# A change to a kernel

A Trainium2 kernel in raw Bass. Each change is traced through the code before it is run; then its result is given, and at the end why.

## The inputs

The reference program's inputs, by name, type and shape:

~~~text
x: float32 [8, 1024, 512]
condB_zX: float32 [8]
condB_zY: float32 [8]
condB_zR: float32 [8]
itok_B_0_2: int32 [8]
itok_B_0_7: int32 [8]
itok_B_0_6: int32 [8]
L1_cond_W1: float32 [512, 128]
L1_cond_b1: float32 [128]
L1_cond_v: float32 [128]
L2_cond_weight: float32 [8, 512, 512]
L2_cond_bias: float32 [8, 512]
L3_cond_down_w: float32 [8, 512, 128]
L3_cond_down_b: float32 [8, 128]
L3_cond_up_w: float32 [8, 128, 512]
L3_cond_up_b: float32 [8, 512]
L3_cond_ln_g: float32 [8, 512]
L3_cond_ln_b: float32 [8, 512]
~~~

## The kernel

This version passes the check below. Parts that the changes do not touch are left out, as marked.

~~~python
from contextlib import ExitStack
import numpy as np
import concourse.bass as bass
from concourse import mybir
F32 = mybir.dt.float32
F32R = mybir.dt.float32r
I32 = mybir.dt.int32
ALU = mybir.AluOpType
ACT = mybir.ActivationFunctionType
AX = mybir.AxisListType
P = 128
BIG = -1.0e30
EPS = 1e-5
TABLE = 4
Z_X, Z_Y, CENTRE, MINUS_R = range(TABLE)
# ... lines 16 to 30 left out
def build(nc, x, condB_zX, condB_zY, condB_zR, itok_B_0_2, itok_B_0_7, itok_B_0_6,
          L1_W1, L1_b1, L1_v, L2_w, L2_b, L3_dw, L3_db, L3_uw, L3_ub, L3_g, L3_b, out):
    B, S, D = x.shape
    A = L1_W1.shape[1]
    NJ = S // P
    KD = D // P
# ... lines 37 to 44 left out
    with ExitStack() as ctx:
# ... lines 46 to 71 left out
        x2f = sb("x2f", [P, 2, S])
        x1, x1t, x2h, x2l = [], [], [], []
        for q in range(2):
            with nc.sbuf_tensor(f"x1t{q}", [P, KD, S], F32) as a:
                x1t.append(a)
            x2l.append(sb(f"x2l{q}", [P, KD, S], F32R))
            with nc.sbuf_tensor(f"x1{q}", [P, KD, NJ, P], F32) as a:
                x1.append(a)
            x2h.append(sb(f"x2h{q}", [P, KD, S], F32R))
# ... lines 81 to 99 left out
        zf = x2f[:, 0, :]
# ... lines 101 to 112 left out
        square0 = x2f[:, :, :].rearrange("p i (j d) -> p i j d", j=2)
# ... lines 114 to 211 left out
        x2h_ready = sem("x2h_ready")
        x2l_ready = sem("x2l_ready")
# ... lines 214 to 401 left out
        def _(pool):
# ... lines 403 to 463 left out
            def start_sum(n):
                pool.wait_ge(row_loaded, 48 * n + 48)
                row = start_row[:, n % 2, :]
                pool.tensor_tensor(row, row, up_row[:, :], ALU.add).then_inc(start_ready, 1)
            def rest_difference(n):
                pool.wait_ge(row_loaded, 48 * n + 48)
                row = rest_row[:, n % 2, :]
                pool.tensor_tensor(row, row, up_row[:, :], ALU.subtract).then_inc(rest_ready, 1)
            def root(b, t):
                r = t % OB
                pool.wait_ge(ve_ready, NJ * b + t + 1)
                pool.tensor_tensor(rstd[:, r:r + 1], ve[:, r:r + 1], minus_half[:, :],
                                   ALU.pow).then_inc(rstd_ready, 1)
            def finish(b, t):
                pool.wait_ge(scaled, NJ * b + t + 1)
                pool.wait_ge(base_stored[t % XB], 16 * (NJ // XB * b + t // XB) + 32)
                pool.dma_start(out[bass.ds(b, 1), blk(t), :].rearrange("b p d -> p (b d)"),
                               o_sb[:, t % OB, :], accum_op=ALU.add).then_inc(stored[t % OB], 16)
            def rest_up(n, q):
                pool.wait_ge(wuh_ready, n + 1)
                pool.tensor_tensor(wul[:, q, :], wu[:, :], wuh[:, q, :].bitcast(F32),
                                   ALU.subtract).then_inc(wul_ready, 1)
            def rest_x2(n, q, k):
                pool.wait_ge(x2h_ready, KD * n + k + 1)
                pool.wait_ge(x2s, NG * (KD * n + k + 1))
                pool.tensor_tensor(x2l[q][:, k, :], x2f[:, k % 2, :], x2h[q][:, k, :].bitcast(F32),
                                   ALU.subtract).then_inc(x2l_ready, 1)
            def opening():
                constants()
                open_slots()
            def first():
                rest_difference(0)
                add_below(1, 0)
                add_below(1, 1)
                left_and_right(1, 0)
                left_and_right(1, 1)
                add_below(1, 2)
                add_below(1, 3)
                left_and_right(1, 2)
                start_sum(0)
# ... lines 504 to 510 stand in the diff
            def steady(b, n, m, q):
                if m is not None:
                    left_and_right(m, 0)
                    add_below(m, 0)
                    add_below(m, 1)
                root(b, 1)
                finish(b, 0)
                if m is not None:
                    left_and_right(m, 1)
                rest_up(n, q)
                root(b, 2)
                rest_difference(n)
                if m is not None:
                    add_below(m, 2)
                start_sum(n)
                root(b, 3)
                finish(b, 1)
                rest_x2(n, q, 0)
                if m is not None:
                    add_below(m, 3)
                finish(b, 2)
                root(b, 4)
                rest_x2(n, q, 1)
                if m is not None:
                    left_and_right(m, 2)
                rest_x2(n, q, 2)
                root(b, 5)
                rest_x2(n, q, 3)
                finish(b, 3)
                finish(b, 5)
                finish(b, 4)
                if m is not None:
# ... lines 543 to 565 left out
        def _(pe):
# ... lines 567 to 592 left out
            def spread_scalars():
                pe.wait_ge(scalars_in, 16 * SCALAR_DMAS)
                pe.wait_ge(ones_made, 1)
                mm(scalars, ones[0:1, :], raw3[0:1, :, :].rearrange("p q b -> p (q b)"), start=True, stop=True
                   ).then_inc(scalars_ps, 1)
            def sum_sides(t):
                pe.wait_ge(rows_seeded, t + 1)
                if t == 0:
                    pe.wait_ge(sides_made, 1)
                mm(row_ps[t], sides, xn[:, t // 2, t % 2, 1:D + 1], start=False, stop=False, skip_group_check=True)
            def sum_ends(t):
                if t == 0:
                    pe.wait_ge(ends_ready, 1)
                    pe.wait_ge(edges_split, 2)
                mm(row_ps[t], ends[:, t, :], edge_parts, start=False, stop=True, skip_group_check=True
                   ).then_inc(rows_summed, 1)
# ... lines 609 to 630 left out
            def down_through_w(n):
                pe.wait_ge(wn_ready, n + 1)
                pe.wait_ge(wt_loaded, 48 * n + 48)
                pe.wait_ge(th_ready, 2 * n + 2)
                if n == 0:
                    pe.wait_ge(sb_read, 2)
                for hb in range(KD):
                    for ob in range(KD):
                        ins = mm(v_bank(n)[:, blk(hb)], wn[:, ob, blk(hb)], wd[:, ob, :],
                                 start=ob == 0, stop=ob == KD - 1)
                ins.then_inc(v_ps, 1)
                pe.wait_ge(down_b_made, KD * n + KD)
                mm(bz_bank(n), down_b[:, :], ones[:, 0:1], start=True, stop=True).then_inc(bz_ps, 1)
# ... lines 644 to 659 left out
            def transpose_first_w(hb):
                pe.wait_ge(wn_ready, 1)
                pe.wait_ge(rows_taken, NJ)
                if hb == 3:
                    pe.wait_ge(wtl_ready, 1)
                for ob in range(KD):
                    ins = pe.transpose(w0_ps[hb][:, blk(ob)], wn[:, ob, blk(hb)], ident[:, :])
                ins.then_inc(wt_ps, 1)
            def clear_banks():
                pe.wait_ge(wtl_ready, 4)
                for t in range(YB):
                    ins = mm(ys[t][:, :], ends[0:1, 3, :], zh[0:1, 0:D], start=True, stop=True)
                ins.then_inc(banks_cleared, 1)
            def transpose_p(n, h):
                pe.wait_ge(pn_ready, 2 * n + h + 1)
                if n:
                    pe.wait_ge(vl_ready, n + 1)
                    pe.wait_ge(bz_ready, n + 1)
                for j in range(4 * h, 4 * h + 4):
                    ins = pe.transpose(pair_a[:, blk(j)], pn[:, blk(j)], ident[:, :])
                ins.then_inc(pt_ps, 1)
# ... lines 681 to 707 left out
            def adapter_down(n, q):
                pe.wait_ge(x2s, KD * NG * n + 3 * NG)
                pe.wait_ge(vl_ready, n + 1)
                for h, ks in ((0, (0, 1)), (1, (0, 1)), (0, (2,)), (1, (2,)), (0, (3,)), (1, (3,))):
                    for k in ks:
                        if h == 0:
                            pe.wait_ge(x2l_ready, KD * n + k + 1)
                        ins = split_product(pair_a[:, half(h)], (
                            (vh[:, k, :], x2h[q][:, k, half(h)]), (vl[:, k, :], x2h[q][:, k, half(h)]),
                            (vh[:, k, :], x2l[q][:, k, half(h)])), k == 0, k == KD - 1)
                    if k == KD - 1:
                        ins.then_inc(z_ps, 1)
            def linear(b, q, t):
                y = bank(b, t)
                pe.wait_ge(y_seeded, NJ * b + t + 1)
                for k in range(KD):
                    if t == 0 and (k != 1 or b == 0):
                        pe.wait_ge(wtl_ready, w_parts(b) + ((1, 1, 2, 3) if b else (1, 2, 3, 4))[k])
                    ins = split_product(y[:, :], (
                        (x2h[q][:, k, blk(t)], wth[:, k, :]), (x2h[q][:, k, blk(t)], wtl[:, k, :]),
                        (x2l[q][:, k, blk(t)], wth[:, k, :])), False, k == KD - 1)
                ins.then_inc(y_ps, 1)
            def adapter_up(b, q, t):
                y = bank(b, t)
                pe.wait_ge(x3_ready, NJ * b + t + 1)
                if t == 0:
                    pe.wait_ge(wul_ready, b + 1)
                if t % (NJ // 2) == 0:
                    pe.wait_ge(zl_ready, 2 * b + t // (NJ // 2) + 1)
                ins = split_product(y[:, :], (
                    (zh[:, blk(t)], wuh[:, q, :]), (zh[:, blk(t)], wul[:, q, :]),
                    (zl[:, blk(t)], wuh[:, q, :])), False, True)
                ins.then_inc(u_ps, 1)
            def opening():
                fill(ys[0][:, :])
                keep_warm()
                spread_scalars()
                fill(ys[1][:, :])
                fill(ys[2][:, :])
                fill(cbank)
                sum_sides(0)
                keep_warm()
                sum_sides(1)
                sum_ends(0)
                sum_sides(2)
                sum_ends(1)
                sum_sides(3)
                sum_ends(2)
                sum_ends(3)
                transpose_x1(0, 0, 0)
                sum_sides(4)
                sum_ends(4)
                transpose_x1(0, 0, 1)
                sum_sides(5)
                sum_ends(5)
                sum_sides(6)
                sum_ends(6)
                sum_sides(7)
                sum_ends(7)
                transpose_x1(0, 0, 2)
                transpose_x1(0, 0, 3)
                score_hidden(0, 0, 0)
                score_hidden(0, 0, 1)
                spread_scores(0, 0)
                spread_scores(0, 1)
                transpose_first_w(0)
                transpose_first_w(1)
                scores_by_row(0)
                transpose_first_w(2)
                block_sums(0)
                down_through_w(0)
# ... lines 779 to 786 stand in the diff
                pool_blocks(0, 0, 1, (0, 1))
                pool_blocks(0, 0, 1, (2,))
                pool_blocks(0, 0, 2, (0, 1))
                pool_blocks(0, 0, 2, (2,))
                pool_blocks(0, 0, 3, (0, 1))
                pool_blocks(0, 0, 3, (2,))
                clear_banks()
                adapter_down(0, 0)
                linear(0, 0, 0)
                transpose_x1(1, 1, 0)
                transpose_x1(1, 1, 1)
                linear(0, 0, 1)
                score_hidden(1, 1, 0)
                transpose_x1(1, 1, 2)
                transpose_x1(1, 1, 3)
                adapter_up(0, 0, 0)
                adapter_up(0, 0, 1)
                score_hidden(1, 1, 1)
                spread_scores(1, 0)
                spread_scores(1, 1)
                scores_by_row(1)
                linear(0, 0, 2)
                block_sums(1)
                down_through_w(1)
                adapter_up(0, 0, 2)
                linear(0, 0, 3)
                transpose_p(1, 0)
            def steady(b, n, m, q):
                transpose_alpha(n)
                transpose_p(n, 1)
                adapter_up(b, 1 - q, 3)
                pool_blocks(n, q, 0, (0,))
                pool_blocks(n, q, 0, (1,))
                pool_blocks(n, q, 0, (2,))
                pool_blocks(n, q, 1, (0, 1))
                pool_blocks(n, q, 1, (2,))
                linear(b, 1 - q, 4)
                pool_blocks(n, q, 2, (0, 1))
                pool_blocks(n, q, 2, (2,))
                adapter_up(b, 1 - q, 4)
                linear(b, 1 - q, 5)
                pool_blocks(n, q, 3, (0, 1))
                pool_blocks(n, q, 3, (2,))
                linear(b, 1 - q, 6)
                adapter_up(b, 1 - q, 5)
                linear(b, 1 - q, 7)
                transpose_w(n, 0)
                adapter_up(b, 1 - q, 6)
                adapter_down(n, q)
                adapter_up(b, 1 - q, 7)
                transpose_w(n, 1)
                if m is not None:
                    transpose_x1(m, 1 - q, 0)
                transpose_w(n, 2)
                linear(n, q, 0)
                if m is not None:
                    transpose_x1(m, 1 - q, 1)
                linear(n, q, 1)
                if m is not None:
                    score_hidden(m, 1 - q, 0)
                    transpose_x1(m, 1 - q, 2)
# ... lines 848 to 855 left out
                linear(n, q, 2)
                if m is not None:
                    block_sums(m)
                    down_through_w(m)
                linear(n, q, 3)
# ... lines 861 to 863 left out
            def last():
                linear(LAST, 1, 4)
                adapter_up(LAST, 1, 3)
                linear(LAST, 1, 5)
                adapter_up(LAST, 1, 4)
                linear(LAST, 1, 6)
                adapter_up(LAST, 1, 5)
                adapter_up(LAST, 1, 6)
                linear(LAST, 1, 7)
# ... lines 873 to 875 left out
        def _(act):
            def copy(dst, src):
                return act.activation(dst, src, ACT.Identity)
            def reflect(m, c):
                act.wait_ge(x_loaded[c], 16 * m + 16)
                copy(xn[:, c, :, 0:D + 2:D + 1], xn[:, c, :, 2:D:D - 3]).then_inc(halo, 1)
            def scale_rows(m, c):
                act.wait_ge(below_added[c], 16 * BELOW_DMAS[c] * m)
                act.activation(xu[:, c, :, :], xu[:, c, :, :], ACT.Identity,
                               scale=scalar(Z_Y, m)).then_inc(scaled_rows, 1)
# ... lines 886 to 894 left out
            def scale_edges():
# ... lines 896 to 898 left out
                act.activation(edges_y, edges, ACT.Identity, scale=zy).then_inc(edges_scaled, 1)
                act.activation(edge_parts[0:EDGE, :], edges, ACT.Identity, scale=zy).then_inc(edges_split, 1)
# ... lines 901 to 904 left out
            def seed_rows(c):
# ... lines 906 to 909 left out
                for j in range(2):
                    act.activation(row_ps[2 * c + j], xd[:, c % 2, j, :], ACT.Identity,
                                   scale=scalar(Z_X, 0)).then_inc(rows_seeded, 1)
            def centre(m, c):
                act.wait_ge(around, NC * (m - 1) + c + 1)
                act.activation(xd[:, c % 2, :, :], xn[:, c, :, 1:D + 1], ACT.Identity,
                               bias=scalar(CENTRE, m), scale=scalar(MINUS_R, m)
                               ).then_inc(c_done, 1)
# ... lines 918 to 923 left out
            def hidden(n, h):
                wait_past(act, p_mm, KD * n)
                act.wait_ge(h_ps, 2 * n + h + 1)
                act.activation(th[:, half(h)], hidden_ps[h], ACT.Tanh,
                               bias=b1_col[:, 0:1]).then_inc(th_ready, 1)
# ... lines 929 to 938 left out
            def round_v(n):
                act.wait_ge(v_ps, n + 1)
                wait_past(act, z_ps, 2 * n)
                copy(vh[:, :, :], v_bank(n).rearrange("p (k q) -> p k q", k=KD)
                     ).then_inc(vh_ready, 1)
# ... lines 944 to 966 left out
            def round_x2(n, q, k):
                act.wait_ge(x2s, NG * (KD * n + k + 1))
                copy(x2h[q][:, k, :], x2f[:, k % 2, :]).then_inc(x2h_ready, 1)
# ... lines 970 to 973 left out
                act.activation(zf[:, half(h)], pair_a[:, half(h)], ACT.Relu,
                               bias=bz[:, 0:1]).then_inc(zf_ready, 1)
                act.activation(zh[:, half(h)], pair_a[:, half(h)], ACT.Relu,
                               bias=bz[:, 0:1]).then_inc(zf_ready, 1)
            def seed(b, t):
                act.wait_ge(start_ready, b + 1)
                if NJ * b + t < YB:
                    act.wait_ge(banks_cleared, 1)
                else:
                    act.wait_ge(y_free, NJ * b + t - YB + 1)
                copy(bank(b, t)[:, :], start_row[:, b % 2, :]).then_inc(y_seeded, 1)
            def scale(b, t):
                o = o_sb[:, t % OB, :]
                act.wait_ge(rstd_ready, NJ * b + t + 1)
                act.wait_ge(y_free, NJ * b + t + 1)
                act.activation(o, o, ACT.Identity, scale=rstd[:, t % OB:t % OB + 1]).then_inc(scaled, 1)
            def store_base(b, t):
                act.wait_ge(x3_ready, NJ * b + t + 1)
                act.dma_start(out[bass.ds(b, 1), blk(t), :].rearrange("b p d -> p (b d)"),
                              x3[:, t % XB, :]).then_inc(base_stored[t % XB], 16)
            def store_last(t):
                act.wait_ge(last_sum, t - FIRST_LAST + 1)
                act.dma_start(out[LAST:LAST + 1, blk(t), :].rearrange("b p d -> p (b d)"),
                              o_sb[:, t % OB, :]).then_inc(last_stored[t % OB], 16)
            def opening():
                load_scalars()
                load_edges()
                reflect(0, 0)
                square(0)
                square(1)
                seed_rows(0)
                reflect(0, 1)
                scale_edges()
                reflect(0, 2)
                seed_rows(1)
                seed_rows(2)
                reflect(0, 3)
                square(2)
                seed_rows(3)
                square(3)
                keep_x1t(0, 0, 0)
                keep_x1t(0, 0, 1)
                keep_x1t(0, 0, 2)
                keep_x1t(0, 0, 3)
                hidden(0, 0)
                hidden(0, 1)
                round_up(0, 0)
                round_first_w(0)
                round_first_w(1)
                round_first_w(2)
            def first():
                reflect(1, 0)
                reflect(1, 1)
                small_exps(0)
                row_exps(0)
                scale_rows(1, 0)
                round_v(0)
                scale_rows(1, 1)
                reflect(1, 2)
                centre(1, 0)
                keep_p(0, 0)
                keep_p(0, 1)
                keep_alpha(0)
                round_first_w(3)
                round_x2(0, 0, 0)
                round_x2(0, 0, 1)
                round_x2(0, 0, 2)
                round_x2(0, 0, 3)
                scale_rows(1, 2)
                centre(1, 1)
                reflect(1, 3)
                seed(0, 0)
                seed(0, 1)
                adapter_relu(0, 0)
                scale_rows(1, 3)
                adapter_relu(0, 1)
                seed(0, 2)
                centre(1, 2)
                keep_x1t(1, 1, 0)
                keep_x1t(1, 1, 1)
                centre(1, 3)
                round_up(1, 1)
                keep_x1t(1, 1, 2)
                keep_x1t(1, 1, 3)
                store_base(0, 1)
                hidden(1, 0)
                scale(0, 0)
                seed(0, 3)
                hidden(1, 1)
                store_base(0, 0)
            def steady(b, n, m, q):
                if m is not None:
                    reflect(m, 0)
                small_exps(n)
                if m is not None:
                    reflect(m, 1)
                row_exps(n)
                round_v(n)
                keep_p(n, 0)
                store_base(b, 2)
                keep_alpha(n)
                keep_p(n, 1)
                seed(b, 4)
                scale(b, 1)
                if m is not None:
                    reflect(m, 2)
                    scale_rows(m, 0)
                store_base(b, 3)
                round_x2(n, q, 0)
                if m is not None:
                    centre(m, 0)
                seed(b, 5)
                round_x2(n, q, 1)
                seed(b, 6)
                scale(b, 2)
                scale(b, 3)
                if m is not None:
                    scale_rows(m, 1)
                store_base(b, 4)
                if m is not None:
                    scale_rows(m, 2)
                scale(b, 4)
                seed(b, 7)
                store_base(b, 5)
                round_x2(n, q, 2)
                if m is not None:
                    scale_rows(m, 3)
                round_x2(n, q, 3)
                round_w(n, 0)
                if m is not None:
                    centre(m, 1)
                scale(b, 5)
                seed(n, 0)
                adapter_relu(n, 0)
                if m is not None:
                    reflect(m, 3)
# ... lines 1110 to 1112 left out
                seed(n, 1)
                store_base(b, 6)
                store_base(b, 7)
                if m is not None:
                    centre(m, 2)
                    keep_x1t(m, 1 - q, 0)
                    keep_x1t(m, 1 - q, 1)
                scale(b, 6)
                if m is not None:
                    centre(m, 3)
                    keep_x1t(m, 1 - q, 2)
                    keep_x1t(m, 1 - q, 3)
                seed(n, 2)
                store_base(n, 0)
                scale(b, 7)
                if m is not None:
                    hidden(m, 0)
                store_base(n, 1)
                scale(n, 0)
                if m is not None:
                    round_up(m, 1 - q)
                    hidden(m, 1)
                seed(n, 3)
            def last():
                seed(LAST, 4)
                seed(LAST, 5)
                scale(LAST, 1)
                seed(LAST, 6)
                store_last(3)
                seed(LAST, 7)
# ... lines 1143 to 1153 left out
        def _(dve):
# ... lines 1155 to 1166 left out
            def write_table():
# ... lines 1168 to 1176 left out
                centre = table[:, CENTRE, :]
                link(dve.tensor_scalar(centre, zx, -2.0, 1.0, ALU.mult, ALU.add))
                link(dve.scalar_tensor_tensor(out=centre, in0=zy, scalar=-2.0, in1=centre,
                                              op0=ALU.mult, op1=ALU.add))
                dve.tensor_tensor(centre, centre, zr, ALU.add).then_inc(table_made, 1)
# ... lines 1182 to 1188 left out
            def make_ends():
                dve.wait_ge(ends_made, 1)
                dve.tensor_copy(ends, ends_f).then_inc(ends_ready, 1)
            def split_edges():
                dve.wait_ge(edges_scaled, 1)
                dve.wait_ge(edges_split, 1)
                dve.tensor_tensor(edge_parts[EDGE:2 * EDGE, :], edges_y, edge_parts[0:EDGE, :].bitcast(F32),
                                  ALU.subtract).then_inc(edges_split, 1)
            def add_sides(c):
                dve.wait_ge(halo, c + 1)
                wait_past(dve, rows_seeded, 2 * c - 2)
                dve.tensor_tensor(xd[:, c % 2, :, :], xn[:, c, :, 0:D], xn[:, c, :, 2:D + 2],
                                  ALU.add).then_inc(sides_added, 1)
            def add_around(m, c):
                dve.wait_ge(scaled_rows, NC * (m - 1) + c + 1)
                dve.wait_ge(pool_a, NC * (m - 1) + c + 1)
                dve.scalar_tensor_tensor(out=xu[:, c, :, :], in0=xd[:, c % 2, :, :], scalar=scalar(Z_X, m),
                                         in1=xu[:, c, :, :], op0=ALU.mult, op1=ALU.add
                                         ).then_inc(around, 1)
# ... lines 1208 to 1218 left out
            def times_x(m, c):
                dve.wait_ge(c_done, NC * (m - 1) + c + 1)
                dve.tensor_tensor(xd[:, c % 2, :, :], xd[:, c % 2, :, :], xn[:, c, :, 1:D + 1],
                                  ALU.mult).then_inc(own_done, 1)
            def diffuse(m, q, c):
                dve.wait_ge(own_done, NC * (m - 1) + c + 1)
                wait_past(dve, y_ps, NJ * (m - 2) + 2 * c + 2)
                dve.tensor_tensor(x1[q][:, :, 2 * c:2 * c + 2, :].rearrange("p k j i -> p j k i"),
                                  xd[:, c % 2, :, :].rearrange("p j (k i) -> p j k i", i=P),
                                  xu[:, c, :, :].rearrange("p j (k i) -> p j k i", i=P),
                                  ALU.add).then_inc(l0_done, 1)
            def add_identity(n):
                if n == 0:
                    dve.wait_ge(const_made, 1)
                dve.wait_ge(wn_loaded, 16 * n + 16)
                ident_all = ident[:, :].rearrange("p (o h) -> p o h", o=1).to_broadcast([P, KD, P])
                dve.tensor_tensor(w_diagonal, w_diagonal, ident_all, ALU.add).then_inc(wn_ready, 1)
            def weigh_down(n):
                dve.wait_ge(wt_loaded, 48 * n + 48)
                wait_past(dve, bz_ps, n)
                dve.tensor_scalar(down_b[:, :], wd[:, 0, :], b_col[:, 0:1], None, ALU.mult).then_inc(down_b_made, 1)
                for ob in range(1, KD):
                    dve.wait_ge(down_b_made, KD * n + ob)
                    dve.scalar_tensor_tensor(out=down_b[:, :], in0=wd[:, ob, :], scalar=b_col[:, ob:ob + 1],
                                             in1=down_b[:, :], op0=ALU.mult, op1=ALU.add).then_inc(down_b_made, 1)
# ... lines 1244 to 1255 left out
            def maxima(n):
# ... lines 1257 to 1265 left out
                front.mark(dve.tensor_tensor(ARG[:, 0:NJ], SN, MI, ALU.subtract))
# ... lines 1267 to 1269 left out
                front.mark(dve.tensor_tensor(by_j(ARG[:, NJ:NJ + NB]), by_j(KM), mcar_all, ALU.subtract))
# ... lines 1271 to 1273 left out
                dve.tensor_tensor(ARG[:, NJ + NB:], MCAR, M, ALU.subtract).then_inc(arg_ready, 1)
            def rest_v(n):
                dve.wait_ge(vh_ready, n + 1)
                dve.tensor_tensor(vl[:, :, :], v_bank(n).rearrange("p (k q) -> p k q", k=KD),
                                  vh[:, :, :].bitcast(F32), ALU.subtract).then_inc(vl_ready, 1)
            def block_weights(n):
                dve.wait_ge(g_ps, n + 1)
                dve.wait_ge(ex_ready, n + 1)
                front.mark(dve.tensor_tensor(prod[:, 0, :, :], ZG.rearrange("p (o i) -> p o i", o=1
                                             ).to_broadcast([P, NJ, NJ]), by_j(KAP), ALU.mult))
                front.wait(dve, n)
                dve.tensor_reduce(CC[:, 0:NJ], prod[:, 0, :, :], AX.X, ALU.add).then_inc(cc_ready, 1)
# ... lines 1286 to 1304 left out
            def adapter_bias(n):
                dve.wait_ge(wt_loaded, 48 * n + 48)
                dve.wait_ge(bz_ps, n + 1)
                wait_past(dve, zf_ready, 4 * n)
                dve.tensor_tensor(bz[:, :], bz_bank(n), bd_col[:, :], ALU.add).then_inc(bz_ready, 1)
            def rest_w(n, part):
                lo, hi = W_PARTS[part][0], W_PARTS[part][-1] + 1
                dve.wait_ge(wth_ready, w_parts(n) + part + 1)
                dve.tensor_tensor(wtl[:, lo:hi, :], w_ps[part].rearrange("p (k q) -> p k q", k=hi - lo),
                                  wth[:, lo:hi, :].bitcast(F32), ALU.subtract).then_inc(wtl_ready, 1)
            def rest_first_w(hb):
                dve.wait_ge(wth_ready, hb + 1)
                dve.tensor_tensor(wtl[:, hb, :], w0_ps[hb][:, :], wth[:, hb, :].bitcast(F32),
                                  ALU.subtract).then_inc(wtl_ready, 1)
            def carry_products(n, k):
                dve.wait_ge(p_mm, KD * n + k + 1)
                for g, (j0, j1) in enumerate(GROUPS):
                    sums = front_ps[:, GROUP_BANK[k % 2][g], 0:(j1 - j0) * (P + 1)].rearrange(
                        "p (o i c) -> p o i c", o=1, c=P + 1)[:, :, :, P]
                    ins = dve.tensor_tensor(prod[:, k % 2, :, j0:j1], sums.to_broadcast([P, NJ, j1 - j0]),
                                            by_j(KAP)[:, :, j0:j1], ALU.mult)
                ins.then_inc(products_made, 1)
            def carry(k):
                return CC[:, (k + 1) * NJ:(k + 2) * NJ]
            def carry_sums(n, k):
                dve.wait_ge(products_made, KD * n + k + 1)
                dve.tensor_reduce(carry(k), prod[:, k % 2, :, :], AX.X, ALU.add).then_inc(carry_made, 1)
            def add_carry(n, k, g):
                if g == GROUP_ORDER[0]:
                    wait_past(dve, x2h_ready, KD * n + k - 1)
                    wait_past(dve, x2l_ready, KD * n + k - 1)
                    if k == 0:
                        dve.wait_ge(alb_ready, n + 1)
                        wait_past(dve, zl_ready, 2 * n)
                    dve.wait_ge(carry_made, KD * n + k + 1)
                j0, j1 = GROUPS[g]
                for j in range(j0, j1):
                    o = (j - j0) * (P + 1)
                    ins = dve.scalar_tensor_tensor(
# ... lines 1344 to 1349 stand in the diff
                                  ALU.subtract).then_inc(zl_ready, 1)
            def moments(b, t):
                r = t % OB
                if t == 0:
                    back.start()
                dve.wait_ge(u_ps, NJ * b + t + 1)
                back.mark(dve.bn_stats(stats[:, r, :], bank(b, t)[:, :]))
                back.wait(dve, b)
                dve.memset(carrier[:, :], 0.0)
                dve.bn_aggr(mv[:, r, :], stats[:, r, :]).then_inc(mv_ready, 1)
                dve.wait_ge(mv_ready, NJ * b + t + 1)
                if isinstance(b, int) and b == LAST and t - OB >= FIRST_LAST:
                    dve.wait_ge(last_stored[t % OB], 16)
                else:
                    dve.wait_ge(stored[t % OB], 16 * (NJ // OB * b + t // OB) + 16)
                dve.tensor_scalar(ve[:, r:r + 1], mv[:, r, 1:2], EPS, None, ALU.add).then_inc(ve_ready, 1)
            def subtract_mean(b, q, t):
                dve.wait_ge(g_loaded[b % 2], 16 * (b // 2) + 16)
                dve.scalar_tensor_tensor(out=o_sb[:, t % OB, :], in0=bank(b, t)[:, :],
                                         scalar=mv[:, t % OB, 0:1], in1=g_row[:, q, :],
                                         op0=ALU.subtract, op1=ALU.mult).then_inc(y_free, 1)
            def keep_x3(b, t):
                dve.wait_ge(rest_ready, b + 1)
                dve.wait_ge(y_ps, NJ * b + t + 1)
                if b == LAST and t - XB >= FIRST_LAST:
                    dve.wait_ge(last_sum, t - XB - FIRST_LAST + 1)
                else:
                    dve.wait_ge(base_stored[t % XB], 16 * (NJ // XB * b + t // XB) + 16)
                dve.tensor_tensor(x3[:, t % XB, :], bank(b, t)[:, :], rest_row[:, b % 2, :],
                                  ALU.add).then_inc(x3_ready, 1)
            def sum_last(t):
                dve.wait_ge(rstd_ready, NJ * LAST + t + 1)
                dve.wait_ge(x3_ready, NJ * LAST + t + 1)
                dve.wait_ge(y_free, NJ * LAST + t + 1)
                o = o_sb[:, t % OB, :]
                dve.scalar_tensor_tensor(out=o, in0=o, scalar=rstd[:, t % OB:t % OB + 1], in1=x3[:, t % XB, :],
                                         op0=ALU.mult, op1=ALU.add).then_inc(last_sum, 1)
            def opening():
                write_table()
                add_sides(0)
                make_ends()
                make_sides()
                add_sides(1)
                split_edges()
                add_sides(2)
                first_diffuse(0, 0)
                first_diffuse(0, 1)
                add_sides(3)
                first_diffuse(0, 2)
                first_diffuse(0, 3)
                add_identity(0)
                weigh_down(0)
                mask_scores(0, 0)
                mask_scores(0, 1)
            def first():
                maxima(0)
                rest_first_w(0)
                block_weights(0)
                rest_first_w(1)
                rest_first_w(2)
                row_weights(0)
                probabilities(0, 0)
# ... lines 1412 to 1421 stand in the diff
                add_carry(0, 0, 0)
                add_carry(0, 0, 1)
                carry_products(0, 1)
                carry_sums(0, 1)
                add_carry(0, 1, 2)
                add_carry(0, 1, 0)
                add_carry(0, 1, 1)
                carry_products(0, 2)
                carry_sums(0, 2)
                rest_first_w(3)
                add_carry(0, 2, 2)
                add_carry(0, 2, 0)
                add_carry(0, 2, 1)
                carry_products(0, 3)
                carry_sums(0, 3)
# ... lines 1437 to 1442 stand in the diff
                keep_x3(0, 0)
                add_around(1, 3)
                times_x(1, 2)
                diffuse(1, 1, 2)
                rest_z(0, 0)
                keep_x3(0, 1)
                times_x(1, 3)
                diffuse(1, 1, 3)
                rest_z(0, 1)
                moments(0, 0)
                subtract_mean(0, 0, 0)
                add_identity(1)
                weigh_down(1)
                mask_scores(1, 0)
                mask_scores(1, 1)
            def steady(b, n, m, q):
                maxima(n)
                moments(b, 1)
                block_weights(n)
                subtract_mean(b, 1 - q, 1)
                keep_x3(b, 2)
                row_weights(n)
                adapter_bias(n)
                rest_v(n)
                probabilities(n, 0)
                probabilities(n, 1)
                keep_x3(b, 3)
                moments(b, 2)
                subtract_mean(b, 1 - q, 2)
                moments(b, 3)
                subtract_mean(b, 1 - q, 3)
                carry_products(n, 0)
                carry_sums(n, 0)
                add_carry(n, 0, 2)
                add_carry(n, 0, 0)
                carry_products(n, 1)
                add_carry(n, 0, 1)
                carry_sums(n, 1)
                if m is not None:
                    add_around(m, 0)
                add_carry(n, 1, 2)
                keep_x3(b, 4)
                add_carry(n, 1, 0)
                add_carry(n, 1, 1)
                carry_products(n, 2)
                if m is not None:
                    times_x(m, 0)
# ... lines 1490 to 1492 left out
                if m is not None:
                    diffuse(m, 1 - q, 0)
                subtract_mean(b, 1 - q, 4)
                carry_products(n, 3)
                keep_x3(b, 5)
# ... lines 1498 to 1503 left out
                keep_x3(b, 6)
                moments(b, 5)
                if m is not None:
                    add_around(m, 1)
                rest_w(n, 0)
                keep_x3(b, 7)
                subtract_mean(b, 1 - q, 5)
                if m is not None:
                    times_x(m, 1)
                moments(b, 6)
                if m is not None:
                    add_around(m, 2)
                subtract_mean(b, 1 - q, 6)
                if m is not None:
                    diffuse(m, 1 - q, 1)
# ... lines 1519 to 1522 left out
                if m is not None:
                    times_x(m, 2)
                    add_around(m, 3)
                    diffuse(m, 1 - q, 2)
                keep_x3(n, 0)
                if m is not None:
                    times_x(m, 3)
                    diffuse(m, 1 - q, 3)
                rest_z(n, 0)
                keep_x3(n, 1)
                moments(n, 0)
                subtract_mean(n, q, 0)
                if m is not None:
                    add_identity(m)
                    weigh_down(m)
                rest_z(n, 1)
# ... lines 1539 to 1541 left out
            def last():
                moments(LAST, 1)
                subtract_mean(LAST, 1, 1)
                keep_x3(LAST, 2)
                keep_x3(LAST, 3)
# ... lines 1547 to 1549 left out
                keep_x3(LAST, 4)
# ... lines 1551 to 1553 left out
                keep_x3(LAST, 5)
# ... lines 1555 to 1557 left out
                keep_x3(LAST, 6)
# ... lines 1559 to 1563 left out
                keep_x3(LAST, 7)
# ... lines 1565 to 1588 left out
~~~

## The check

Each version is built for the chip and then run in the instruction-level simulator with its race detector on. The run must end, and the outputs must be finite and agree with the reference within bounds. A version can fail by a data race, a semaphore race, a deadlock, NaN or inf, wrong values, a read of memory that it has not written, or a refusal by the build. The simulator fills memory that was never written with NaN and refuses most reads of bytes that still belong to an earlier tile.

## Change 1, to the kernel above

~~~diff
--- before.py
+++ after.py
@@ -504,7 +504,6 @@
                 rest_x2(0, 0, 0)
                 rest_x2(0, 0, 1)
                 rest_x2(0, 0, 2)
-                rest_x2(0, 0, 3)
                 rest_up(0, 0)
                 left_and_right(1, 3)
                 root(0, 0)
@@ -779,8 +778,8 @@
                 transpose_first_w(3)
                 transpose_p(0, 0)
             def first():
+                transpose_p(0, 1)
                 transpose_alpha(0)
-                transpose_p(0, 1)
                 pool_blocks(0, 0, 0, (0,))
                 pool_blocks(0, 0, 0, (1,))
                 pool_blocks(0, 0, 0, (2,))
@@ -1344,6 +1343,11 @@
                         out=x2f[:, k % 2, blk(j)], in0=alb[:, blk(j)], scalar=carry(k)[:, j:j + 1],
                         in1=front_ps[:, GROUP_BANK[k % 2][g], o:o + P], op0=ALU.mult, op1=ALU.add)
                 ins.then_inc(x2s, 1)
+            def last_first_rest_x2():
+                dve.wait_ge(x2h_ready, KD)
+                dve.wait_ge(x2l_ready, KD - 1)
+                dve.tensor_tensor(x2l[0][:, KD - 1, :], x2f[:, (KD - 1) % 2, :],
+                                  x2h[0][:, KD - 1, :].bitcast(F32), ALU.subtract).then_inc(x2l_ready, 1)
             def rest_z(n, h):
                 dve.wait_ge(zf_ready, 4 * n + 2 * h + 2)
                 dve.tensor_tensor(zl[:, half(h)], zf[:, half(h)], zh[:, half(h)].bitcast(F32),
@@ -1412,10 +1416,6 @@
                 probabilities(0, 1)
                 rest_v(0)
                 adapter_bias(0)
-                add_around(1, 0)
-                add_around(1, 1)
-                times_x(1, 0)
-                diffuse(1, 1, 0)
                 carry_products(0, 0)
                 carry_sums(0, 0)
                 add_carry(0, 0, 2)
@@ -1437,6 +1437,11 @@
                 add_carry(0, 3, 2)
                 add_carry(0, 3, 0)
                 add_carry(0, 3, 1)
+                last_first_rest_x2()
+                add_around(1, 0)
+                times_x(1, 0)
+                diffuse(1, 1, 0)
+                add_around(1, 1)
                 times_x(1, 1)
                 diffuse(1, 1, 1)
                 add_around(1, 2)
~~~

### Trace

1. Hunks in order.
 - Pool `first()`: `rest_x2(0, 0, 3)` goes. It read x2f slot 1 and x2h[0], wrote x2l[0][:, 3, :], and added 1 to x2l_ready.
 - PE `first()`: `transpose_p(0, 1)` now precedes `transpose_alpha(0)`. This touches pair_a and pt_ps.
 - DVE: new `last_first_rest_x2`, with waits on x2h_ready and x2l_ready, writing the same x2l slice.
 - DVE `first()`: `add_around(1, 0)`, `add_around(1, 1)`, `times_x(1, 0)` and `diffuse(1, 1, 0)` leave their place before `carry_products(0, 0)`.
 - DVE `first()`: after `add_carry(0, 3, 1)` come the new helper, then `add_around(1, 0)`, `times_x(1, 0)`, `diffuse(1, 1, 0)`, `add_around(1, 1)`. These touch xu, xd, x1[1], and the semaphores around, own_done and l0_done.
 - ACT has no hunk.

2. Does the moved subtraction have legal operands and ordered inputs? Both inputs are fp32 in SBUF over all P partitions, the output is the F32R x2l tensor, and `.bitcast(F32)` is the form that `rest_x2` used. Its x2f slot is (4-1) % 2 = 1, written by `add_carry(0, 3, g)` on the same queue. DVE program order alone does not make a read-after-write safe, as the Trainium skill's VectorE page warns. However, `dve.wait_ge(x2h_ready, KD)` needs `round_x2(0, 0, 3)`, which itself waits `x2s >= NG * 4`, so all the sums of k = 3 have completed. That input is ordered.

3. Can two increments of x2l_ready meet one wait? Pool supplies 1, 2, 3 for k = 0, 1, 2. The helper waits for `KD - 1` = 3, then makes 4. Pool's next increment is `rest_x2(1, 1, 0)`, which needs x2h_ready 5 and x2s at NG * 5. Those sums come from `add_carry(1, 0, ...)`, whose `wait_past(dve, x2l_ready, KD * n + k - 1)` asks for about 3, and which sits later on the DVE queue than the helper. VectorE is a strict FIFO, so value 4 belongs to the helper. `adapter_down(0, 0)` at k = 3 waits for 4 and gets it there.

4. Does the PE swap wait on something behind it? `transpose_p(0, 1)` waits `pn_ready >= 2`. DVE's `probabilities(0, 1)` stands before the moved block in `first()`, so its place is unaffected. On ACT, `keep_p(0, 0)` and `keep_p(0, 1)` precede `keep_alpha(0)`, which suits the new order. The bodies of `transpose_alpha` and `keep_alpha` are left out, so the bank sharing there is not judged.

5. Who waits for the moved `add_around(1, 0)`? Its increment is `).then_inc(around, 1)`. On ACT, `centre(1, 0)` has `act.wait_ge(around, NC * (m - 1) + c + 1)`, which is 0 + 0 + 1 = 1. The ACT `first()` order is: `scale_rows(1, 0)`, `round_v(0)`, `scale_rows(1, 1)`, `reflect(1, 2)`, `centre(1, 0)`, `keep_p(0, 0)`, `keep_p(0, 1)`, `keep_alpha(0)`, `round_first_w(3)`, `round_x2(0, 0, 0)` to `round_x2(0, 0, 3)`. ACT therefore stops at `centre(1, 0)` until DVE completes `add_around(1, 0)`.

6. Can DVE reach `add_around(1, 0)` without anything that ACT issues later? Before it now stands the helper, with `dve.wait_ge(x2h_ready, KD)`, that is 4. x2h_ready is incremented by `round_x2`, and for n = 0 all four calls lie behind `centre(1, 0)` on ACT. DVE needs x2h_ready = 4, ACT needs around = 1, and each stands before the other's producer. No printed line elsewhere increments either semaphore.

7. Where does DVE stop in practice? Possibly sooner. `add_carry(0, 0, 2)` has `dve.wait_ge(alb_ready, n + 1)`, and from its name alb_ready would be produced by `keep_alpha(0)`, also behind `centre(1, 0)`; that body is left out. `carry_products(0, 0)` waits on p_mm, which pool_blocks would raise after reading kept probabilities. Even if both passed, `add_carry(0, 2, 2)` has `wait_past(dve, x2h_ready, KD * n + k - 1)` on an increment from `round_x2`, and the helper's wait for 4 is certain. Before the change `add_around(1, 0)` preceded all of these waits, so around reached 1 first.

8. Remaining place: `add_around(1, 1)` now follows `diffuse(1, 1, 0)`. `centre(1, 1)` comes after the four `round_x2` calls on ACT, so it would fit the new DVE order. The cycle is only through c = 0.

9. Weighing: the subtraction and the x2l_ready counts close. The cycle of step 6 rests on unconditional waits and the in-order ACT and DVE queues, so it holds on every schedule. The forecast is that ACT halts at `centre(1, 0)`, DVE halts at or before `last_first_rest_x2`, and the run never ends.

Verdict before the run: it deadlocks (chance of passing: 3 in 100).

### Result

The version deadlocked.

~~~text
DeadlockException: Deadlock detected!
simulate(): machine quiescent with 47 timeline(s) still parked — deadlock:
  core 0 I-1717: parked on SemWait { wait: SyncWait { sync_type: semaphore, id: 155, ant_name: Some("pt_ready"), wait_mode: sem_ge_imm, wait_value: Some(1), wait_reg: None }, receive_overhead_ns: 29 }
  core 0 I-184: parked on SemWait { wait: SyncWait { sync_type: semaphore, id: 126, ant_name: Some("start_ready"), wait_mode: sem_ge_imm, wait_value: Some(1), wait_reg: None }, receive_overhead_ns: 0 }
  core 0 I-4496: parked on SemWait { wait: SyncWait { sync_type: semaphore, id: 134, ant_name: Some("around"), wait_mode: sem_ge_imm, wait_value: Some(1), wait_reg: None }, receive_overhead_ns: 8 }
[cut]
~~~

## Trying a fix

Step 6 found the cycle: `around` at 1 is `centre(1, 0)`; `pt_ready` is likely `pool_blocks`. `start_ready` at 1 shows Pool short of `start_sum(0)`: likely `left_and_right(1, 2)` awaits `diffuse(1, 1, 0)` for xd slot 0, while the helper needs three `rest_x2`. Both calls must follow. The message is cut.

~~~diff
--- before.py
+++ after.py
@@ -500,5 +500,4 @@
                 add_below(1, 2)
                 add_below(1, 3)
-                left_and_right(1, 2)
                 start_sum(0)
                 rest_x2(0, 0, 0)
@@ -506,4 +505,5 @@
                 rest_x2(0, 0, 2)
                 rest_up(0, 0)
+                left_and_right(1, 2)
                 left_and_right(1, 3)
                 root(0, 0)
@@ -1030,5 +1030,4 @@
                 scale_rows(1, 1)
                 reflect(1, 2)
-                centre(1, 0)
                 keep_p(0, 0)
                 keep_p(0, 1)
@@ -1039,4 +1038,5 @@
                 round_x2(0, 0, 2)
                 round_x2(0, 0, 3)
+                centre(1, 0)
                 scale_rows(1, 2)
                 centre(1, 1)
~~~

ACT now issues all four `round_x2` calls before it waits for `around`, and Pool issues its three `rest_x2` calls before `left_and_right(1, 2)`. The helper can therefore pass and release both. The third sum of sides still precedes `add_around(1, 2)` in need. The risk lies in the left-out bodies of `left_and_right` and `transpose_alpha`, where another wait or shared bank may show; the printed counts all close. Chance of passing: 85 in 100.

The patched version passed the check.

The run passes with both moves, so the order of step 6 is cured; the Pool move rested on left-out lines of `left_and_right`, and neither move ran alone. "Both calls must follow" is too strong: putting `add_around(1, 0)`, `times_x(1, 0)` and `diffuse(1, 1, 0)` back ahead of DVE's carries would also break both cycles. The change stays whole; early `centre(1, 0)` and `left_and_right(1, 2)` are given up. The patched version was not run on a chip.

## Why change 1 failed

The deciding rule is the code's waits plus the Trainium skill's statement that ACT and DVE queues are strict FIFO: a queue cannot reach a producer behind its own parked wait. Before the change, `add_around(1, 0)` ahead of `carry_products(0, 0)` let ACT pass `centre(1, 0)`, and `diffuse(1, 1, 0)` there likely let Pool pass `left_and_right(1, 2)`. Unsatisfiable waits would hang a chip too (not run).

The trace in hindsight. The forecast was right, and steps 5 and 6 decided it. Step 7 guessed from a name that `keep_alpha` raises "alb_ready", and its `pool_blocks` link rested on left-out lines; the parked "pt_ready" wait makes an earlier DVE stop likely without naming its instruction. The trace did not follow the Pool queue, where `left_and_right(1, 2)` likely needs the moved `diffuse(1, 1, 0)`. Step 4 left the bank sharing of the PE swap open; the patched version keeps that swap and passes.

To carry over. When a producer moves later on one in-order queue, find every instruction on another queue that waits for it. List what each of those queues issues afterwards, and check whether the producer now stands behind a wait that needs any of it, directly or through a further queue.
